# A change to a kernel

A Trainium2 kernel in raw Bass. Each change is traced through the code before it is run; then its result is given, and at the end why.

## The inputs

From the reference program:

~~~python
kernel_name = 'mk_macaron_d4_jaxref_r8_9af52e'
~~~

The reference program's inputs, by name, type and shape:

~~~text
L0_attn_x: float32 [2, 512, 256]
L0_attn_W_xy: float32 [512, 256]
L0_attn_ig_w: float32 [16, 16, 16]
L0_attn_ig_b: float32 [16, 16]
L0_attn_ag_w: float32 [16, 16, 16]
L0_attn_ag_b: float32 [16, 16]
L0_attn_a_param: float32 [256]
L0_attn_conv_w: float32 [4, 256]
L0_attn_conv_b: float32 [256]
L0_attn_W_resid: float32 [256, 256]
L0_ffn_w_gate: float32 [1024, 256]
L0_ffn_w_up: float32 [1024, 256]
L0_ffn_w_down: float32 [256, 1024]
L1_attn_ln_w: float32 [256]
L1_attn_ln_b: float32 [256]
L1_attn_W_in: float32 [256, 768]
L1_attn_b_in: float32 [768]
L1_attn_W_out: float32 [256, 256]
L1_attn_b_out: float32 [256]
L1_ffn_gate_w: float32 [8, 256]
L1_ffn_W: float32 [256, 256]
L1_ffn_atoms: float32 [64, 2048]
L1_ffn_expert_atom_weights: float32 [8, 64]
L1_ffn_importance: float32 [8, 2048]
L1_ffn_mask_idx: int32 [2048]
L2_attn_Wq: float32 [256, 256]
L2_attn_bq: float32 [256]
L2_attn_Wk: float32 [256, 256]
L2_attn_bk: float32 [256]
L2_attn_Wv: float32 [256, 256]
L2_attn_bv: float32 [256]
L2_attn_Wo: float32 [256, 256]
L2_attn_bo: float32 [256]
L2_ffn_Wr: float32 [8, 256]
L2_ffn_Wg: float32 [8, 176, 256]
L2_ffn_Wu: float32 [8, 176, 256]
L2_ffn_Wd: float32 [8, 256, 176]
L2_ffn_Wsg: float32 [352, 256]
L2_ffn_Wsu: float32 [352, 256]
L2_ffn_Wsd: float32 [256, 352]
L3_attn_W_Q: float32 [16, 128, 256]
L3_attn_W_K: float32 [16, 128, 256]
L3_attn_W_V: float32 [16, 128, 256]
L3_attn_W_O: float32 [16, 256, 128]
L3_ffn_weight: float32 [256, 256]
L3_ffn_bias: float32 [256]
~~~

## The kernel

This version passes the check below. Parts that the changes do not touch are left out, as marked.

~~~python
from contextlib import ExitStack
import numpy as np
import concourse.bass as bass
from concourse import mybir
ALU = mybir.AluOpType
ACT = mybir.ActivationFunctionType
AX_X = mybir.AxisListType.X
F32 = mybir.dt.float32
F32R = mybir.dt.float32r
BF16 = mybir.dt.bfloat16
I32 = mybir.dt.int32
U32 = mybir.dt.uint32
# ... lines 13 to 16 left out
TT = T // P
# ... lines 18 to 80 left out
def build(nc, a, out, stop=N_UNITS):
    with ExitStack() as ctx:
# ... lines 83 to 85 left out
        def sem(name):
            if name in REUSED:
                name = REUSED[name][0]
            if name not in sems:
                sems[name] = ctx.enter_context(nc.semaphore(name))
            return sems[name]
# ... lines 92 to 118 left out
        drh = sb("drh", [P, E * 2 * D + 2 * D], F32R)
        with ExitStack() as alias:
            wo_raw = alias.enter_context(nc.sbuf_tensor("wo_raw", [P, H * D], F32))
        drl = sb("drl", [P, E * 2 * D + 2 * D], F32R)
# ... lines 123 to 132 left out
        def f32(ap):
            return ap.bitcast(F32)
# ... lines 135 to 230 left out
        def units_done(eng, k):
            if (k + 1) // 2:
                eng.wait_ge(sem("x_res0"), 4 * ((k + 1) // 2))
# ... lines 234 to 243 left out
        def dr(at, n):
            return drh[:, at:at + n], drl[:, at:at + n]
        LN_AT = {u: u for u in range(N_UNITS)} | {20: 19, 19: 20}
        def dve_stats(v, u, tiles=range(TT)):
            if u >= stop:
                return
            b = u % 2
            if u < 2:
                v.wait_ge(sem(f"x_in{b}"), 16)
            else:
                v.wait_ge(sem(f"x_res{b}"), 4 * (u // 2))
            for i in tiles:
                v.bn_stats(stats[:, b, i, :], x[:, TT * b + i, :]).then_inc(sem("ln_stats"), 1)
            k = LN_AT[u]
            if tiles[-1] < TT - 1:
                return
            for i in range(TT):
                v.wait_ge(sem("ln_stats"), TT * k + i + 1)
                v.bn_aggr(mv[:, b, i, :], stats[:, b, i, :]).then_inc(sem("ln_aggr"), 1)
            v.wait_ge(sem("ln_aggr"), TT * (k + 1))
            if u in NORM_ACT:
                v.tensor_scalar(negm[:, b, :], mv[:, b, :, 0], -1.0, None, ALU.mult).then_inc(sem("ln_negm"), 1)
            v.tensor_scalar(veps[:, b, :], mv[:, b, :, 1], EPS, None, ALU.add).then_inc(sem("ln_veps"), 1)
# ... lines 267 to 277 left out
        def dve_norm(v, u, tiles=range(TT)):
            if u >= stop:
                return
            b = u % 2
            if u in NORM_ACT and not (KIND[u] == LIN1 and tiles[-1] == TT - 1):
                return
            if u not in NORM_ACT:
                v.wait_ge(sem("ln_rstd"), LN_AT[u] + 1)
                if u >= 2:
                    v.wait_ge(sem("ln_T"), 2 * (LN_AT[u - 2] + 1))
                for i in tiles:
                    v.tensor_scalar(xn[:, b, i, :], x[:, TT * b + i, :], mv[:, b, i, 0:1], rstd[:, b, i:i + 1],
                                    ALU.subtract, ALU.mult).then_inc(sem("ln_xn"), 1)
            if KIND[u] == LIN1 and tiles[-1] == TT - 1:
                for i in range(TT):
                    v.wait_ge(sem("ln_xn"), TT * u + i + 1)
                    v.bn_stats(l_st[:, 6 * i:6 * i + 6], xn[:, b, i, :]).then_inc(sem("l_stats"), 1)
                for i in range(TT):
                    v.wait_ge(sem("l_stats"), TT * b + i + 1)
                    v.bn_aggr(l_mv[:, 2 * i:2 * i + 2], l_st[:, 6 * i:6 * i + 6]).then_inc(sem("l_aggr"), 1)
# ... lines 298 to 305 left out
        def dve_ln(v, u):
            dve_stats(v, u)
            dve_norm(v, u)
# ... lines 309 to 362 left out
        def pe_warm(pe, n, bank):
            pe.wait_ge(sem("const_ob"), 1)
            for _ in range(n):
                pe.matmul(ps[:, bank, :], onesb[:, :], onesb[:, :].rearrange("p (o n) -> p o n", o=1).to_broadcast([P, TT, P]),
                          start=True, stop=True, skip_group_check=True)
# ... lines 368 to 436 left out
        def pool_resident(g, name, done_unit=None, pieces=None):
            cols, k = RES[name]
            n, at = cols // k, RES_AT[name]
            dh, dlo = {"wt": (drh, drl), "sh2": (whf, wlf)}.get(name, (rch, rcl))
# ... lines 441 to 514 left out
        def ffn_loop(eng, u, step, first, last):
            n = CHUNKS[KIND[u]]
            first()
# ... lines 518 to 525 left out
        def pe_ffn(pe, u):
# ... lines 527 to 536 left out
            def down(j, p, first=False, final=False):
                pe.wait_ge(sem("ffn_lo"), f0 + 1 + j)
                pe.wait_ge(sem("w_split"), r0 + 1 + j)
                if first:
                    units_done(pe, u)
                for t in range(TT):
                    last = mm3(pe, acc(t), (ffn_hh[:, p, t * P:(t + 1) * P], ffn_hl[:, p, t * P:(t + 1) * P]),
                               w(p, W_DOWN, D), first and t % 2 == 0, final)
# ... lines 545 to 547 left out
            def first():
# ... lines 549 to 553 left out
                down(0, 0, first=True)
# ... lines 555 to 566 left out
            ffn_loop(pe, u, step, first, last)
        def act_ffn(s, u):
# ... lines 569 to 580 left out
            def first():
# ... lines 582 to 588 left out
            ffn_loop(s, u, step, first, last)
        def dve_ffn(v, u):
# ... lines 591 to 604 left out
            def first():
                step(0, 0)
                step(1, 1)
                dve_stats(v, u + 1)
            def last(n):
                dve_norm(v, u + 1)
# ... lines 611 to 614 left out
            ffn_loop(v, u, step, first, last)
# ... lines 616 to 858 left out
        def dve_combine(v, u, part):
            b, m = u % 2, MOE2_AT[u] // 2
            late = u == 17
            for k in range(2):
                a_ = 2 * part + k
                v.wait_ge(sem(f"m_got{a_ % 4}"), 16 * (2 * (2 * m + b) + (1 if late else a_ // 4) + 1))
                if k:
                    v.wait_ge(*since("m_comb", 2 * TT * (2 * m + b) + a_))
                xt = x[:, TT * b + part, :]
                ins = v.scalar_tensor_tensor(out=xt, in0=m_late[:, a_, :] if late else m_gath[:, a_ % 4, :], scalar=m_w[:, b, part, k:k + 1], in1=xt,
                                             op0=ALU.mult, op1=ALU.add)
                ins.then_inc(sem("m_comb"), 1)
                if k:
                    v.wait_ge(*since("m_comb", 2 * TT * (2 * m + b) + a_ + 1))
                    v.sem_inc(sem(f"x_res{b}"), 1)
        def dve_moe2(v, u):
# ... lines 875 to 952 left out
                then(v.tensor_reduce(m_rs, m_ex, AX_X, ALU.add))
                settled()
                then(v.reciprocal(m_ri, m_rs))
                settled()
                then(v.scalar_tensor_tensor(out=m_w, in0=m_ex[:, :, :, 0:2], scalar=0.5,
                                            in1=m_ri.rearrange("p b (i o) -> p b i o", o=1).to_broadcast([P, NB, TT, 2]),
                                            op0=ALU.mult, op1=ALU.mult))
            def x_lo(n):
                v.wait_ge(*since("t_xhi", n + 1))
                if n >= 2:
                    v.wait_ge(*since("t_gu", n - 1))
                v.tensor_tensor(xt_full(xl, n), ps[:, 2 + n % 2, 0:D], f32(xt_full(xh, n)), ALU.subtract)\
                    .then_inc(sem("t_xlo"), 1)
            def h(n):
                v.wait_ge(*since("t_s", n + 1))
                if n >= 2:
                    v.wait_ge(*since("t_hT", n - 1))
                v.tensor_tensor(m_h[:, n % 2, 0:P], m_ts[:, n % 2, 0:P], ps[:, 4 + n % 2, FE:FE + P], ALU.mult)
                def twice(t):
                    return t.rearrange("p (o n) -> p o n", o=1).to_broadcast([P, 2, FE - P])
                v.tensor_tensor(m_h[:, n % 2, P:2 * P].rearrange("p (o n) -> p o n", o=2)[:, :, 0:FE - P],
                                twice(m_ts[:, n % 2, P:FE]), twice(ps[:, 4 + n % 2, FE + P:2 * FE]), ALU.mult)\
                    .then_inc(sem("t_h"), 1)
            def h_lo(n):
                v.wait_ge(*since("t_hhi", n + 1))
                if n >= 2:
                    v.wait_ge(*since("t_down", n - 1))
                v.tensor_tensor(m_hTl[:, n % 2, 0:P], ps[:, 6 + n % 2, 0:P], f32(m_hTh[:, n % 2, 0:P]), ALU.subtract)
                low = m_hTh[HF:P, n % 2, P:2 * P]
                v.tensor_tensor(low, ps[HF:P, 6 + n % 2, P:2 * P], f32(low), ALU.subtract).then_inc(sem("t_hlo"), 1)
            dve_stats(v, u + 1)
            top(0)
            v.memset(m_h[:, :, FE:D], 0.0).then_inc(sem("m_hpad"), 1)
            chunk_h(0, 0)
            index(0)
            chunk_lo(0, 0)
            dve_norm(v, u + 1)
            chunk_h(0, 1)
            chunk_lo(0, 1)
            place(0)
            chunk_h(0, 2)
            chunk_lo(0, 2)
            dve_T(v, u + 1)
            table(0)
            residual(0)
            top(1)
            chunk_h(1, 0)
            index(1)
            chunk_lo(1, 0)
            place(1)
            chunk_h(1, 1)
            chunk_lo(1, 1)
            table(1)
            chunk_h(1, 2)
            chunk_lo(1, 2)
            for n in range(n0 - 1, n0 + N2 + 1):
                if n + 1 < n0 + N2:
                    x_lo(n + 1)
                if n == n0 - 1:
                    residual(1)
                if n == n0 + 4:
                    weights()
                if n0 <= n < n0 + N2:
                    h(n)
                if n == n0 + N2 - 1:
# ... lines 1018 to 1031 stand in the diff
            b, q = u % 2, MOE2_AT[u]
            g.wait_ge(*since("r2_pos", q + 1))
            g.wait_ge(sem("ln_xn"), TT * (u + 1))
            g.wait_ge(sem("m_xzero"), 16 * 8)
            for i in range(TT):
                for k in range(2):
                    c = 2 * i + k
                    g.indirect_dma_start(out=xs[b][:, :],
                                         out_offset=bass.IndirectOffsetOnAxis(ap=m_pos[:, b, c:c + 1], axis=0),
                                         in_=xn[:, b, i, :], in_offset=None).then_inc(sem(f"m_scat{b}"), 16)
        def pool_gather_y(g, u, half):
            b, q = u % 2, MOE2_AT[u]
            if half == 0:
                for p in range(2):
                    last = N2 * (q // 2) + NT * (b + 1)
                    g.wait_ge(*since(f"m_out{p}", 16 * ((last + 1 - p) // 2)))
                if b == 0:
                    g.wait_ge(*since("sh_lo", SH_CH * 2 * (q // 2 + 1)))
            for c in range(TT * half, TT * half + TT):
                if u < 17 and 2 * TT * q + c >= 4:
                    g.wait_ge(*since("m_comb", 2 * TT * q + c - 3))
                g.indirect_dma_start(out=m_late[:, c, :] if u == 17 else m_gath[:, c % 4, :], out_offset=None, in_=ys[b][:, :],
                                     in_offset=bass.IndirectOffsetOnAxis(ap=m_pos[:, b, c:c + 1], axis=0))\
                    .then_inc(sem(f"m_got{c % 4}"), 16)
        def pool_moe2(g, u):
            m = MOE2_AT[u] // 2
# ... lines 1058 to 1063 stand in the diff
            pool_gather_y(g, u, 1)
            pool_ln(g, u + 2)
        def pool_wo3(g):
            for k in range(4):
                at = slice(k * SLOT, (k + 1) * SLOT)
                g.wait_ge(*since("wo_raw", 16 * 4))
                g.tensor_scalar(drh[:, at], wo_raw[:, at], 1.0, 1.0, ALU.mult, ALU.mult).then_inc(sem("wo_hi"), 1)
                g.wait_ge(*since("wo_hi", k + 1))
                g.tensor_tensor(drl[:, at], wo_raw[:, at], f32(drh[:, at]), ALU.subtract).then_inc(sem("wo_lo"), 1)
        def sp_wo3(sp):
            units_done(sp, 16)
            for k in range(4):
                sp.dma_start(wo_raw[:, k * SLOT:(k + 1) * SLOT], a["wo3"][:, k * SLOT:(k + 1) * SLOT])\
                    .then_inc(sem("wo_raw"), 16)
        def sp_moe2(sp, u):
            m = MOE2_AT[u] // 2
            n0 = N2 * m
            def load(n):
                j, b = n % NT, (n - n0) // NT
                if j == 0:
                    sp.wait_ge(*since(f"m_scat{b}", 16 * 2 * TT * (m + 1)))
                    sp.wait_ge(*since("r2_logits", 2 * (m + 1)))
                if n >= 4:
                    sp.wait_ge(*since("t_x", n - 3))
                sp.dma_start(m_xs[:, n % 4, :], xs[b][j * P:(j + 1) * P, :]).then_inc(sem(f"m_in{n % 4}"), 16)
            def store(n):
                j, b = n % NT, (n - n0) // NT
                sp.wait_ge(*since("t_y", n + 1))
                sp.dma_start(ys[b][j * P:(j + 1) * P, :], m_y[:, n % 2, :]).then_inc(sem(f"m_out{n % 2}"), 16)
            for n in range(n0, n0 + 4):
                load(n)
            for n in range(n0, n0 + N2 + 3):
                if n + 4 < n0 + N2:
                    load(n + 4)
                if n - 3 >= n0:
                    store(n - 3)
                if m == 1 and n == n0 + N2:
                    sp.wait_ge(*since("t_x", n0 + N2))
                    sp.wait_ge(sem("x_res0"), 4 * 9)
                    sp.wait_ge(*since("sh_lo", SH_CH * 2 * NB))
                    for p in range(2):
                        sp_chunks(sp, 20, 0, p)
        FFN_UNITS = [u for u in range(N_UNITS) if KIND[u] == FFN0]
        RG_IG, RG_AG, RG_WR = 1024, 1280, 1536
        def pe_rglru(pe, u):
            if u % 2:
                return
            pe.wait_ge(sem("w_split"), RAW0["rglru"] + 2)
            def project(b):
                for m in range(4):
                    mm3c(pe, ps[:, RG_BANKS[b][m], :], [rc(c * 512 + m * P, P) for c in range(DC)],
                         [xT(b, c) for c in range(DC)]).then_inc(sem("rg_xy"), 1)
            def gates(b, c):
                pe.wait_ge(sem("rg_clo"), DC * b + c + 1)
                mm3(pe, ps[:, RG_BANKS[b][c], :], rc(RG_IG + c * P, P), (rg_ch[b][:, c, :], rg_cl[b][:, c, :]), True, True)\
                    .then_inc(sem("rg_gates"), 1)
                pe.wait_ge(sem("rg_gelu"), DC * b + c + 1)
                mm3(pe, ps[:, RG_BANKS[b][DC + c], :], rc(RG_AG + c * P, P), (rg_ch[b][:, c, :], rg_cl[b][:, c, :]),
                    True, True).then_inc(sem("rg_gates"), 1)
            def out(b):
                pe.wait_ge(sem("rg_glo"), DC * (b + 1))
                units_done(pe, u + b)
                for t in range(TT):
                    last = mm3c(pe, acc(t), [(rg_ch[b][:, c, t * P:(t + 1) * P], rg_cl[b][:, c, t * P:(t + 1) * P])
                                             for c in range(DC)], [rc(RG_WR + c * D, D) for c in range(DC)])
                    if t % 2:
# ... lines 1130 to 1141 left out
            pe_warm(pe, 6, 2)
            for name, count, n in (("rg_n", 3, 6), ("rg_m2", 1, 8), ("rg_m2", 2, 8), ("rg_m2", 4, 6), ("rg_in", 2, 8),
                                   ("rg_scan", 2, 6)):
                pe.wait_ge(sem(name), count)
                pe_warm(pe, n, 2)
            out(0)
            for name, count, n in (("rg_in", 4, 4), ("rg_scan", 4, 5)):
                pe.wait_ge(sem(name), count)
                pe_warm(pe, n, 2)
            out(1)
            pe.wait_ge(sem("x_res0"), 8)
            pe_warm(pe, 8, 2)
# ... lines 1154 to 1217 left out
        def dve_rglru(v, u):
# ... lines 1219 to 1267 left out
            dve_stats(v, u + 1)
            conv(0, 0)
            dve_norm(v, u + 1)
# ... lines 1271 to 1291 left out
            dve_stats(v, u + 2)
            dve_norm(v, u + 2)
            dve_residual(v, u + 1, 1.0, [("rg_out", 3), ("rg_out", 4)])
            dve_T(v, u + 2)
        def pe_moe1(pe, u):
# ... lines 1297 to 1302 left out
            def pair(k):
                for t in range(TT):
                    if not isinstance(k, int) or k > 0:
                        pe.wait_ge(sem("moe_acc"), 2 * TT * pairs * m - 2 * TT + 2 * t + 2 + k * 2 * TT)
                    for c in range(DC):
                        at = (c * E + k * 2) * D
                        r = drh[:, bass.ds(at, 2 * D)], drl[:, bass.ds(at, 2 * D)]
                        last = mm3(pe, ps[:, 2 + t, :], xTt(b, c, t), r, c == 0, c == DC - 1)
                    last.then_inc(sem("moe_mm"), 1)
                    if isinstance(k, int) and k == 0 and t == 0:
                        pe_logits_T(pe, u)
            pair(0)
            with pe.Fori(1, pairs) as k:
                pair(k)
            pe.wait_ge(sem("rt_step"), R_OPS * ROUTED.index(u) + 1)
            pe_T(pe, u + 1)
            units_done(pe, u)
            for t in range(TT):
                last = mm3c(pe, acc(t), [xTt(b, c, t) for c in range(DC)],
                            [dr(RES_AT["wt"] + c * D, D) for c in range(DC)])
                if t % 2:
                    last.then_inc(sem("moe_w"), 1)
        def act_moe1(s, u):
            act_router(s, u)
            if u in (10, 11):
                for e in range(4 * (u - 10), 4 * (u - 10) + 4):
                    act_expert_hi(s, 0, e)
            act_norm(s, u + 1)
            act_T(s, u + 1)
        def dve_moe1(v, u):
            b, m = u % 2, MOE_AT[u]
            pairs = E // 2
            dve_router(v, u, 0)
            stats_at = 0 if KIND[min(u + 1, N_UNITS - 1)] == LIN1 else 1
            for k in range(pairs):
                for t in range(TT):
                    v.wait_ge(sem("moe_mm"), TT * pairs * m + TT * k + t + 1)
                    for e in range(2):
                        n = 2 * TT * pairs * m + 2 * (TT * k + t) + e
                        if positive(n):
                            v.wait_ge(sem("moe_acc"), n)
                        xt = x[:, TT * b + t, :]
                        v.scalar_tensor_tensor(out=xt, in0=ps[:, 2 + t, e * D:(e + 1) * D],
                                               scalar=w_moe1[:, t, 2 * k + e:2 * k + e + 1], in1=xt,
                                               op0=ALU.mult, op1=ALU.add).then_inc(sem("moe_acc"), 1)
                    if k == stats_at:
                        dve_stats(v, u + 1, (t,))
                    if k == stats_at + 1:
                        dve_norm(v, u + 1, (t,))
                if k == 2 and KIND[min(u + 1, N_UNITS - 1)] == LIN1:
                    dve_norm2(v, u + 1)
            dve_T(v, u + 1)
            dve_residual(v, u, 0.5, [("moe_w", 2 * m + 1), ("moe_w", 2 * m + 2)])
        def pe_scale3(pe, u):
            b = u % 2
            pe_ready(pe, u)
            pe.wait_ge(sem("q3_ready"), 2)
            if u == 18:
                pe.wait_ge(*since("t_hlo", 2 * N2))
            for t in range(TT):
                n = 0
                for c in range(DC):
                    for half in xTt(b, c, t):
                        last = pe.matmul(acc(t), half, qt[:, c, :], start=(n == 0), stop=(n == 3))
                        n += 1
                if t % 2:
# ... lines 1369 to 1379 stand in the diff
                for p in range(2):
                    n, r = chunk_cols(20, p), RAW0[20] + p
                    s.wait_ge(sem(f"w_raw{p}"), 16 * (RAW0[20] // 2) + 16)
                    s.activation(wh[:, p, 0:n], raw[:, p, 0:n], ACT.Copy).then_inc(sem("w_hi"), 1)
                act_norm(s, 20)
                act_T(s, 20)
            if u == 22:
                act_T(s, 23)
        def dve_bias3(v, u):
            v.wait_ge(sem("const_in"), 16 * CONSTS)
            for t in range(TT):
                xt = x[:, TT * (u % 2) + t, :]
                v.scalar_tensor_tensor(out=xt, in0=bias3[:, :], scalar=0.5, in1=xt, op0=ALU.mult, op1=ALU.add)\
                    .then_inc(sem("f3_bias"), 1)
        def dve_residual3(v, u):
            m = F3_AT[u]
            v.wait_ge(*since("f3_bias", 4 * (m + 1)))
            dve_residual(v, u, 0.5, [("f3_out", 2 * m + 1), ("f3_out", 2 * m + 2)])
        def dve_ffn3(v, u):
            if u == 18:
                dve_bias3(v, 18)
                dve_residual3(v, 18)
                dve_stats(v, 20)
                for p in range(2):
                    n = chunk_cols(20, p)
                    v.wait_ge(sem("w_hi"), RAW0[20] + p + 1)
                    v.tensor_tensor(wl[:, p, 0:n], raw[:, p, 0:n], f32(wh[:, p, 0:n]), ALU.subtract)\
                        .then_inc(sem("w_split"), 1)
                dve_T(v, 20)
            if u >= 22:
                dve_stats(v, u + 1)
                dve_bias3(v, u)
                dve_norm(v, u + 1)
                dve_residual3(v, u)
                dve_T(v, u + 1)
        F3_AT = {u: n for n, u in enumerate(v for v in range(N_UNITS) if KIND[v] == FFN3)}
        L_Q, L_WO = 1024, 1792
        def pool_rsqrt(g, dst, src, n, name):
            g.tensor_tensor(dst, src, nhalf[:, 0:n], ALU.pow).then_inc(sem(name), 1)
        def pe_lin1(pe, u):
            b = u % 2
            pe.wait_ge(sem("w_split"), RAW0["lin1"] + 4)
            pe_ready(pe, u)
            for t in range(TT):
                mm3c(pe, ps[:, 2 + t, :], [xTt(b, c, t) for c in range(DC)], [rc(c * 2 * D, 2 * D) for c in range(DC)])\
                    .then_inc(sem("l_kvmm"), 1)
            for k in range(3):
                if k == 0:
                    units_done(pe, u)
                    pe_warm(pe, 9, 7)
                    pe.wait_ge(sem("l_kv"), TT * b + 3)
                mm3c(pe, ps[:, 2 + k, :], [rc(L_Q + (c * 3 + k) * P, P) for c in range(DC)],
                     [xT(b, c) for c in range(DC)]).then_inc(sem("l_qmm"), 1)
            pe_warm(pe, 5, 7)
            units_done(pe, u)
            pe.wait_ge(sem("l_prod"), TT * (b + 1))
            for c in range(DC):
                for t in range(TT):
                    last = pe.matmul(ps[:, 6, c:c + 1], lin_xn[:, b, t, c * P:(c + 1) * P], ones[:, 0:1],
                                     start=(t == 0), stop=(t == TT - 1))
            last.then_inc(sem("l_sum"), 1)
            pe_T(pe, u + 1)
            pe_warm(pe, 6, 7)
            pe.wait_ge(sem("l_qlo"), DC * (b + 1))
            for t in range(TT):
# ... lines 1445 to 1508 left out
            v.scalar_tensor_tensor(out=lin_qa[:, :], in0=ps[:, 2, :], scalar=lin_cols[:, 4:5], in1=lin_feat[:, 0, :],
                                   op0=ALU.add, op1=ALU.mult).then_inc(sem("l_qf"), 1)
            v.wait_ge(sem("l_qmm"), 3 * b + 2)
            v.scalar_tensor_tensor(out=lin_qb[:, :], in0=ps[:, 3, :], scalar=lin_cols[:, 5:6], in1=lin_feat[:, 1, :],
                                   op0=ALU.add, op1=ALU.mult).then_inc(sem("l_qb"), 1)
            v.wait_ge(sem("l_qf"), 4 * b + 1)
            v.wait_ge(sem("l_qb"), b + 1)
            v.tensor_tensor(lin_qa[:, :], lin_qa[:, :], lin_qb[:, :], ALU.add).then_inc(sem("l_qf"), 1)
            v.wait_ge(sem("l_sum"), b + 1)
            v.tensor_copy(lin_a, ps[:, 6, 0:DC]).then_inc(sem("l_a"), 1)
            v.wait_ge(sem("l_a"), b + 1)
            v.wait_ge(sem("l_qf"), 4 * b + 2)
            v.tensor_scalar(lin_qf[:, 0, :], lin_qa[:, :], lin_a[:, 0:1], None, ALU.mult).then_inc(sem("l_qf"), 1)
            v.wait_ge(sem("l_qmm"), 3 * b + 3)
            v.tensor_scalar(lin_qf[:, 1, :], ps[:, 4, :], lin_cols[:, 6:7], lin_a[:, 1:2], ALU.add, ALU.mult)\
                .then_inc(sem("l_qf"), 1)
            for c in range(DC):
                v.wait_ge(sem("l_qhi"), DC * b + c + 1)
                v.tensor_tensor(lin_ql[:, c, :], lin_qf[:, c, :], f32(lin_qh[:, c, :]), ALU.subtract)\
                    .then_inc(sem("l_qlo"), 1)
            dve_T(v, u + 1)
            v.wait_ge(sem("l_xb"), TT * (b + 1))
            dve_residual(v, u, 1.0, [("l_out", 2 * b + 1), ("l_out", 2 * b + 2)])
        A2_HEADS = {14: 0, 15: H}
        A3_HEADS = {20: 2 * H, 21: 3 * H}
        A2_FILL = {14: 0, 15: 4 + 3 * H}
        A3_FILL = {20: 2 * (4 + 3 * H), 21: 2 * (4 + 3 * H) + 7 * H}
        def pe_scores(pe, n, q, k):
            for i in range(TT):
                if positive(n * TT - TT + max(i, 1) + 1):
                    pe.wait_ge(sem("at_nmx"), n * TT - TT + max(i, 1) + 1)
                bank, at = S_AT[i]
                o = ps[:, bank, at:at + KEYS[i]]
                if isinstance(q(i), tuple):
                    last = mm3(pe, o, q(i), k(KEYS[i]), True, True)
                else:
                    last = pe.matmul(o, q(i), k(KEYS[i]), start=True, stop=True, skip_group_check=True)
                last.then_inc(sem("at_s"), 1)
        def dve_min(v, n, par, p, groups=((0, 1), (2,), (3,))):
            for tiles in groups:
                v.wait_ge(sem("at_s"), tiles[-1] + 1 + n * TT)
                if not isinstance(n, int):
                    v.sem_inc(sem("dve_turn"), 1)
                for i in tiles:
                    bank, at = S_AT[i]
                    v.tensor_tensor_reduce(p[:, par, P_AT[i]:P_AT[i + 1]], ps[:, bank, at:at + KEYS[i]],
                                           maskrow[:, T - KEYS[i]:T], 1.0, -NEG, ALU.add, ALU.min,
                                           h_nmx[:, par, i:i + 1]).then_inc(sem("at_nmx"), 1)
        def act_exp(s, n, par, scale, p, tiles=range(TT)):
            for i in tiles:
                s.wait_ge(sem("at_nmx"), max(i, 1) + 1 + n * TT)
                s.activation(p[:, par, P_AT[i]:P_AT[i + 1]], p[:, par, P_AT[i]:P_AT[i + 1]], ACT.Exp,
                             bias=h_nmx[:, par, i:i + 1], scale=scale, accum_out=h_sum[:, par, i:i + 1])\
                    .then_inc(sem("at_exp"), 1)
        def dve_rinv(v, n, par, parts=(0, 1)):
            for part in parts:
                sl = slice(0, TT - 1) if part == 0 else slice(TT - 1, TT)
                v.wait_ge(sem("at_exp"), TT - 1 + part + n * TT)
                v.reciprocal(h_inv[:, par, sl], h_sum[:, par, sl]).then_inc(sem("at_rinv"), 1)
        def pool_norm(g, n, par, p):
            for i in range(TT):
                if i in (0, TT - 1):
                    g.wait_ge(sem("at_rinv"), (1 if i == 0 else 2) + n * 2)
                    if not isinstance(n, int):
                        g.sem_inc(sem("pool_turn"), 1)
                pp = p[:, par, P_AT[i]:P_AT[i + 1]]
# ... lines 1575 to 1583 stand in the diff
                        at = PT_AT[kb] - PT_AT[blocks[0]] + (i - kb) * P
                        last = pe.transpose(ps[:, banks[f], at:at + P], p[:, par, P_AT[i] + kb * P:P_AT[i] + (kb + 1) * P],
                                            ident[:, :])
                last.then_inc(sem("at_fill"), 1)
        def pe_pv(pe, o, fill, v, pth, ptl, start, stop):
            for kb in range(TT):
                if kb < len(FILLS):
                    pe.wait_ge(sem("at_flo"), fill + kb + 1)
                r = slice(PT_AT[kb], PT_AT[kb + 1])
                last = mm3(pe, o[:, kb * P:T], v(kb), (pth[:, r], ptl[:, r]), start and kb == 0, stop and kb == TT - 1)
            return last
        def act_fill(s, fill, bank, dst, cols=T, **how):
            s.wait_ge(sem("at_fill"), fill + 1)
            func = ACT.Identity if how else ACT.Copy
            s.activation(dst, ps[:, bank, 0:cols], func, **how).then_inc(sem("at_fhi"), 1)
        def dve_fill(v, fill, bank, dst, hi, cols=T, bias=None, scale=None):
            v.wait_ge(sem("at_fhi"), fill + 1)
            if scale is not None:
                ins = v.scalar_tensor_tensor(out=dst, in0=ps[:, bank, 0:cols], scalar=scale, in1=f32(hi),
                                             op0=ALU.mult, op1=ALU.subtract)
            elif bias is None:
                ins = v.tensor_tensor(dst, ps[:, bank, 0:cols], f32(hi), ALU.subtract)
            else:
                ins = v.scalar_tensor_tensor(out=dst, in0=ps[:, bank, 0:cols], scalar=bias, in1=f32(hi),
                                             op0=ALU.add, op1=ALU.subtract)
            ins.then_inc(sem("at_flo"), 1)
        def pt_cols(f):
            return PT_AT[FILLS[f][0]], PT_AT[FILLS[f][-1] + 1]
        def a2_v(kb, j):
            lo = slice(j * P, j * P + P)
            return drh[:, kb * 8 * VS:(kb + 1) * 8 * VS][:, lo], drl[:, kb * 8 * VS:(kb + 1) * 8 * VS][:, lo]
        def a2_vslot(hi, kb):
            return (drh if hi else drl)[:, kb * 8 * VS:(kb + 1) * 8 * VS].rearrange("p (h n) -> p h n", h=8)[:, :, 0:HD2]
        def pe_att2(pe, u):
            b, n0, f0 = u % 2, A2_HEADS[u], A2_FILL[u]
            pe.wait_ge(sem("w_split"), RAW0["att2"] + 4)
            pe_ready(pe, u)
            for f in range(4):
                if f == 3:
                    pe_fill_start(pe, f0 + 1)
                at = (f % 2) * 512 + (f // 2) * P
                mm3c(pe, ps[:, f % 3, :], [rc(at + c * D, P) for c in range(DC)], [xT(b, c) for c in range(DC)])\
                    .then_inc(sem("at_fill"), 1)
            if u == 14:
                pe.wait_ge(*since("t_hlo", N2))
            else:
                units_done(pe, u)
            for t in range(TT):
                last = mm3c(pe, acc(t), [xTt(b, c, t) for c in range(DC)], [rc(1024 + c * D, D) for c in range(DC)])
                if t % 2:
                    last.then_inc(sem("a2_v"), 1)
            def scores(h):
                if h == 1:
                    pe.wait_ge(sem("a2_second"), 16 * 6 * (b + 1))
                else:
                    pe.wait_ge(sem(f"a2_stack{h % 2}"), 16 * 6 * ((n0 + h) // 2 + 1 - (h % 2) * (b + 1)))
                pe_scores(pe, n0 + h,
                          lambda i: a2_sq[0:3 * HD2, h % 2, i * P:(i + 1) * P], lambda n: a2_sk[0:3 * HD2, h % 2, 0:n])
            pe_warm(pe, 5, 3)
            scores(0)
            def context(h):
                if h % 8 == 0:
                    pe.wait_ge(sem("a2_vlo"), TT * (2 * b + h // 8 + 1))
                pe_pv(pe, ps[:, 6 + h // 8, :], f0 + 4 + 3 * h, lambda kb: a2_v(kb, h % 8), a2_pth, a2_ptl,
                      h % 8 == 0, h % 8 == 7).then_inc(sem("a2_pv"), 1)
            for h in range(H):
# ... lines 1650 to 1654 left out
                else:
                    pe_warm(pe, 9, 0)
                pe_transpose_p(pe, n0 + h, h % 2, a2_p, [0, 1, 2], [f - 2, f - 1, f] if h else [f0 + 4, f0 + 2, f0 + 3])
# ... lines 1658 to 1665 left out
        def act_att2(s, u):
# ... lines 1667 to 1671 left out
            s.wait_ge(sem("a2_vzero"), 6)
# ... lines 1673 to 1700 left out
        def dve_att2(v, u):
# ... lines 1702 to 1716 left out
            v.wait_ge(sem("a2_vzero"), 6)
# ... lines 1718 to 1722 left out
            for h in range(H):
                if u == 14 and h in (1, 2, 5, 6):
                    dve_combine(v, 13, (1, 2, 5, 6).index(h))
                if 7 <= h < 7 + TT:
                    dve_stats(v, u + 1, (h - 7,))
                if 12 <= h < 12 + TT:
                    dve_norm(v, u + 1, (h - 12,))
# ... lines 1730 to 1790 left out
            for dst, parts in ((a2_sq, (a2_qh, a2_qh, a2_ql)), (a2_sk, (a2_kh, a2_kl, a2_kh))):
                for k, src in enumerate(parts):
                    eng.dma_start(f32(dst[k * HD2:(k + 1) * HD2, h % 2, :]), f32(src[rows, h // 8, :]))\
                        .then_inc(sem(signal), 16)
        V_FILLS, BODY = 2, 14
        SIDE = {20: 19}
        def pair_fills(last):
            names = [("v", 0, 0), ("v", 0, 1)]
            for hh in range(2):
                if not (last and hh == 1):
                    names += [("q", hh, 0), ("k", hh, 0)]
                names += [("p", hh, f) for f in range(3)] + [("z", hh, 0)]
            banks = [1, 2, 0, 1, 2, 0, 1, 2] + ([0, 1, 0, 2] if last else [0, 1, 0, 1, 2, 0])
            seen = {2: -2, 0: -1, 1: -3}
            out_ = {}
            for place, (name, bank) in enumerate(zip(names, banks)):
                out_[name] = (place, bank, seen[bank])
                seen[bank] = place
            return out_
        def pe_att3(pe, u):
            b, n0, f0, r0 = u % 2, A3_HEADS[u], A3_FILL[u], RAW0[u]
            side = SIDE.get(u)
            def fill(base, place, bank, earlier):
                pe_fill_start(pe, base + earlier + 1)
            def qk(hh, banks, starts):
                for k in range(2):
                    pe_fill_start(pe, starts[k])
                    at = k * 2 * D + hh * P
                    mm3c(pe, ps[:, banks[k], :], [w(0, at + c * 2 * P) for c in range(DC)],
                         [xT(b, c) for c in range(DC)]).then_inc(sem("at_fill"), 1)
            def scores(n, fill_done):
                pe.wait_ge(sem("at_flo"), fill_done)
                pe_scores(pe, n, lambda i: (a3_qh[:, i * P:(i + 1) * P], a3_ql[:, i * P:(i + 1) * P]),
                          lambda k: (a3_kh[:, 0:k], a3_kl[:, 0:k]))
            def out_head(h, done, start=False, final=False):
                pe.wait_ge(sem("at_flo"), done)
                r = drh[:, bass.ds(h * D, D)], drl[:, bass.ds(h * D, D)]
                for t in range(TT):
                    last = mm3(pe, acc(t), (a3_zh[:, t * P:(t + 1) * P], a3_zl[:, t * P:(t + 1) * P]), r,
                               start and t % 2 == 0, final)
                    if final and t % 2:
                        last.then_inc(sem("a3_out"), 1)
            def pair(r, first=False, last=False):
                fills = pair_fills(last)
                base = f0 + 2 + r * BODY
                n = r * 2 + n0
                at = {k: base + v[0] for k, v in fills.items()}
                starts = {k: base + v[2] + 1 for k, v in fills.items()}
                bank = {k: v[1] for k, v in fills.items()}
                pe.wait_ge(sem("w_split"), r0 + 2 + r * 2)
                for f in range(2):
                    pe_fill_start(pe, starts["v", 0, f])
                    for t in (2 * f, 2 * f + 1):
                        m = mm3c(pe, ps[:, bank["v", 0, f], (t % 2) * D:(t % 2 + 1) * D], [xTt(b, c, t) for c in range(DC)],
                                 [w(1, c * 2 * P, 2 * P) for c in range(DC)])
                    m.then_inc(sem("at_fill"), 1)
                for hh in range(2):
                    done = last and hh == 1
                    if not done:
                        if hh == 1:
                            pe.wait_ge(sem("w_split"), r0 + 3 + r * 2)
                        qk(1 - hh, [bank["q", hh, 0], bank["k", hh, 0]], [starts["q", hh, 0], starts["k", hh, 0]])
                    if side and first and hh == 1:
                        pe_T(pe, side)
                    if first and hh == 0 and not side:
                        units_done(pe, u)
# ... lines 1857 to 1863 stand in the diff
                        scores(n + (hh + 1), at["k", hh, 0] + 1)
                    if side and first and hh == 1:
                        units_done(pe, u)
                        out_head(0, at["z", 0, 0] + 1, start=True)
                    pe_fill_start(pe, starts["z", hh, 0])
                    pe_pv(pe, ps[:, bank["z", hh, 0], :], at["p", hh, 0],
                          lambda kb: (a3_vh[:, kb, hh * P:(hh + 1) * P], a3_vl[:, kb, hh * P:(hh + 1) * P]),
                          a3_pth, a3_ptl, True, True).then_inc(sem("at_fill"), 1)
                return at
            pe_ready(pe, u)
            pe.wait_ge(sem("w_split"), r0 + 1)
            pe.wait_ge(*since("wo_lo", 4))
            qk(0, [2, 0], [f0 - 1, f0])
            scores(n0, f0 + 2)
            pair(0, first=True)
            with pe.Fori(1, H // 2 - 1) as r:
                pair(r)
            at = pair(H // 2 - 1, last=True)
            pe.wait_ge(sem("at_flo"), f0 + 7 * H - 1)
            pe_T(pe, u + 1)
            out_head(H - 1, at["z", 1, 0] + 1, final=True)
        def act_att3(s, u):
            b, n0, f0 = u % 2, A3_HEADS[u], A3_FILL[u]
            def pair(r, last=False, first=False):
                fills = pair_fills(last)
                base, n = f0 + 2 + r * BODY, r * 2 + n0
                def one(key, dst, cols=T, **how):
                    act_fill(s, base + fills[key][0], fills[key][1], dst, cols, **how)
                for f in range(2):
                    one(("v", 0, f), a3_vh[:, 2 * f:2 * f + 2, :].rearrange("p t n -> p (t n)"))
                for hh in range(2):
                    done = last and hh == 1
                    if not done:
                        one(("q", hh, 0), a3_qh[:, :], scale=-SCALE3)
                        one(("k", hh, 0), a3_kh[:, :])
                    if u in SIDE and first and hh == 1:
                        act_T(s, SIDE[u])
                    for f in range(3):
                        lo, hi = pt_cols(f)
                        one(("p", hh, f), a3_pth[:, lo:hi], hi - lo)
                    if not done:
                        act_exp(s, n + (hh + 1), 1 - hh, -1.0, a3_p)
                    one(("z", hh, 0), a3_zh[:, :])
                    if u in SIDE and first and hh == 0:
                        act_norm(s, SIDE[u])
            act_fill(s, f0, 2, a3_qh[:, :], scale=-SCALE3)
            act_fill(s, f0 + 1, 0, a3_kh[:, :])
            act_exp(s, n0, 0, -1.0, a3_p)
            pair(0, first=True)
            with s.Fori(1, H // 2 - 1) as r:
                pair(r)
            pair(H // 2 - 1, last=True)
            act_T(s, u + 1)
        def dve_att3(v, u):
            b, n0, f0 = u % 2, A3_HEADS[u], A3_FILL[u]
            side = SIDE.get(u)
            def pair(r, last=False, first=False):
                fills = pair_fills(last)
                base, n = f0 + 2 + r * BODY, r * 2 + n0
                def one(key, dst, src, cols=T, scale=None):
                    dve_fill(v, base + fills[key][0], fills[key][1], dst, src, cols, scale=scale)
                for f in range(2):
                    one(("v", 0, f), a3_vl[:, 2 * f:2 * f + 2, :].rearrange("p t n -> p (t n)"),
                        a3_vh[:, 2 * f:2 * f + 2, :].rearrange("p t n -> p (t n)"))
                for hh in range(2):
                    done = last and hh == 1
                    if side and first and hh == 0:
                        dve_combine(v, 17, 2)
                    if not done:
                        one(("q", hh, 0), a3_ql[:, :], a3_qh[:, :], scale=-SCALE3)
                    if side and first and hh == 0:
                        dve_combine(v, 17, 3)
                    if not done:
                        one(("k", hh, 0), a3_kl[:, :], a3_kh[:, :])
                    if side and first and hh == 1:
                        dve_bias3(v, side)
                        dve_T(v, side)
# ... lines 1941 to 1943 left out
                    if side and first and hh == 1:
                        dve_residual3(v, side)
                    if not done:
                        dve_min(v, n + (hh + 1), 1 - hh, a3_p)
                        if side and first and hh == 0:
                            dve_stats(v, side)
                        dve_rinv(v, n + (hh + 1), 1 - hh)
                    one(("z", hh, 0), a3_zl[:, :], a3_zh[:, :])
                    if first and hh == (1 if side else 0):
                        dve_stats(v, u + 1)
# ... lines 1954 to 1956 left out
            if side:
                dve_combine(v, 17, 0)
                dve_combine(v, 17, 1)
            dve_rinv(v, n0, 0)
            pair(0, first=True)
            with v.Fori(1, H // 2 - 1) as r:
                pair(r)
            dve_norm(v, u + 1)
# ... lines 1965 to 1967 left out
        def pool_att3(g, u):
            n0 = A3_HEADS[u]
            def pair(r, last=False, first=False):
                for hh in range(2):
# ... lines 1972 to 1974 left out
                    if u in SIDE and first and hh == 0:
                        pool_ln(g, SIDE[u])
                if first:
                    pool_ln(g, u + 1)
            pair(0, first=True)
# ... lines 1980 to 2013 left out
        def sp_zero_x(sp):
            sp.wait_ge(sem("m_zeros"), 1)
            for b in range(NB):
                for k in range(4):
                    sp.dma_start(xs[b].rearrange("(p r) d -> p (r d)", p=P)[:, k * 960:(k + 1) * 960], f32(drh[:, 0:960]))\
# ... lines 2019 to 2054 left out
        def delta_quarter(q):
# ... lines 2056 to 2058 left out
            return src, drh[:, at:at + 4 * D].rearrange("p (e r) -> p e r", e=4), \
                drl[:, at:at + 4 * D].rearrange("p (e r) -> p e r", e=4)
# ... lines 2061 to 2221 left out
        def pool_start(g):
# ... lines 2223 to 2225 left out
            g.memset(f32(drh[:, 0:960]), 0.0).then_inc(sem("m_zeros"), 1)
# ... lines 2227 to 2493 left out
~~~

## The check

Each version is built for the chip and then run in the instruction-level simulator with its race detector on. The run must end, and the outputs must be finite and agree with the reference within bounds. A version can fail by a data race, a semaphore race, a deadlock, NaN or inf, wrong values, a read of memory that it has not written, or a refusal by the build. The simulator fills memory that was never written with NaN and refuses most reads of bytes that still belong to an earlier tile.

## Change 1, to the kernel above

~~~diff
--- before.py
+++ after.py
@@ -1018,14 +1018,11 @@
                     dve_T(v, u + 2)
                 if n0 <= n - 1:
                     h_lo(n - 1)
-                if m == 0 and 6 <= n - n0 < 12:
-                    k = n - n0 - 6
-                    v.memset(f32((drh, drl)[k % 2][:, (k // 2) * 1536:(k // 2 + 1) * 1536]), 0.0).then_inc(sem("a2_vzero"), 1)
                 late = n - (n0 + NT)
-                if 4 <= late < 4 + TT:
-                    dve_combine(v, u, late - 4)
-                if 8 <= late < 8 + TT:
-                    dve_stats(v, u + 2, (late - 8,))
+                if 5 <= late < 5 + TT:
+                    dve_combine(v, u, late - 5)
+                if 9 <= late < 11:
+                    dve_stats(v, u + 2, (2 * late - 18, 2 * late - 17))
                 if 12 <= late < 14:
                     dve_norm(v, u + 2, (2 * late - 24, 2 * late - 23))
         def pool_scatter_x(g, u):
@@ -1058,6 +1055,9 @@
             pool_ln(g, u + 1)
             pool_scatter_x(g, u)
             pool_scatter_x(g, u + 1)
+            if m == 0:
+                for k in range(6):
+                    g.memset(f32((drh, drl)[k % 2][:, (k // 2) * 1536:(k // 2 + 1) * 1536]), 0.0).then_inc(sem("a2_vzero"), 1)
             if m == 1:
                 pool_wo3(g)
             pool_gather_y(g, u, 0)
@@ -1369,11 +1369,19 @@
                     last.then_inc(sem("f3_out"), 1)
         def pe_ffn3(pe, u):
             if u == 18:
+                pe_warm(pe, 8, 3)
+                pe.wait_ge(sem("x_res0"), 4 * 10)
+                pe_warm(pe, 13, 3)
                 pe_T(pe, 20)
+                pe_warm(pe, 6, 3)
             if u >= 22:
+                if u == 23:
+                    pe_warm(pe, 6, 3)
                 pe_ready(pe, u)
                 units_done(pe, u)
                 pe_scale3(pe, u)
+                if u == 22:
+                    pe_warm(pe, 8, 3)
                 pe_T(pe, u + 1)
         def act_ffn3(s, u):
             if u == 18:
@@ -1575,9 +1583,11 @@
                 g.tensor_scalar(pp, pp, h_inv[:, par, i:i + 1], 1.0, ALU.mult, ALU.mult).then_inc(sem("at_norm"), 1)
         def pe_fill_start(pe, earlier):
             pe.wait_ge(sem("at_flo"), earlier)
-        def pe_transpose_p(pe, n, par, p, banks, earlier):
+        def pe_transpose_p(pe, n, par, p, banks, earlier, warm=0):
             pe.wait_ge(sem("at_norm"), TT + n * TT)
             for f, blocks in enumerate(FILLS):
+                if warm and f == 1:
+                    pe_warm(pe, warm, 7)
                 pe_fill_start(pe, earlier[f])
                 for kb in blocks:
                     for i in range(kb, TT):
@@ -1857,7 +1867,7 @@
                     if not first or (hh == 1 and not side):
                         out_head(r * 2 + (hh - 1), (base if hh == 0 else at["z", 0, 0] + 1), start=first)
                     pe_transpose_p(pe, n + hh, hh, a3_p, [bank["p", hh, f] for f in range(3)],
-                                   [starts["p", hh, f] for f in range(3)])
+                                   [starts["p", hh, f] for f in range(3)], 11 if side and first and hh == 0 else 0)
                     if side and first and hh == 1:
                         pe_scale3(pe, side)
                     if not done:
~~~

### Trace

**Step 1. The hunks.**
- `dve_moe2`: six zeroing memsets of `drh`/`drl` (`a2_vzero`) leave the Vector queue. `dve_combine` moves from late 4..7 to late 5..8. `dve_stats(u + 2)` goes from one tile at late 8..11 to two tiles at late 9 and 10.
- `pool_moe2`: the six memsets run on Pool for m == 0, after both scatters and before `pool_gather_y(g, u, 0)`.
- `pe_ffn3`: `pe_warm` into bank 3 around `pe_T(20)` with a wait `x_res0 >= 40`; further warms of bank 3 for units 22 and 23.
- `pe_transpose_p`: a `warm` argument, filling bank 7 before f == 1.
- `pe_att3`: passes 11 only for `side and first and hh == 0`, so unit 20 only.

**Step 2. Loop arithmetic in `dve_moe2`.** `xs` is viewed as 128 × 3840 floats. With D = 256 that is 1920 rows, so NT = 15 and N2 = 30. The loop reaches n = n0+30, so late reaches 15. Combine: late 5,6,7,8 gives parts 0,1,2,3. Stats: late 9 gives `(0, 1)`, late 10 gives `(2, 3)`. Norm: late 12 and 13 are unchanged. No tile is missed or repeated.

**Step 3. Are the stats read too early?** For u+2 = 14, `dve_stats` waits `x_res0 >= 28`. The four increments for unit 12 come from parts 0..3, the last at late 8, each after a wait on `m_comb`. Late 9 therefore finds the count met by work already issued on the same queue. With tiles `(0, 1)`, `tiles[-1] < TT - 1` is 1 < 3 and returns; with `(2, 3)` it goes on to the aggregates, which wait `TT * k + i + 1`. Four `ln_stats` increments per unit, as before.

**Step 4. Could the shifted combine jam Pool, SP and Vector?** Part 0 needs `m_got0` and `m_got1` from gather half 0. That gather waits `m_out0 >= 16*8` and `m_out1 >= 16*7` when q = 0: last = 15, (16)//2 = 8, (15)//2 = 7, the stores of n = 0..14. When Vector reaches late 5 (n = 20) it has issued `h(20)` and `h_lo(19)`, further ahead than before. Gather c = 4 waits `m_comb` 1, which part 0 gives. Stats now end at late 10 rather than 11, so the rstd for unit 14 is not delayed behind the norm at late 12. No new cycle arises.

**Step 5. Who may still read `drh`/`drl` when Pool zeroes them?** The old place sat behind many `t_*` waits; the new one sits behind those of `pool_scatter_x`, none of them a `t_*` wait. The ranges are 3 × 1536 = 4608 columns, the full width E*2*D + 2*D.
- `sp_zero_x` reads `drh[:, 0:960]`: closed by `g.wait_ge(sem("m_xzero"), 16 * 8)`.
- `pe_moe1(11)` reads experts and `wt`, the last read being the `dr(RES_AT["wt"] ...)` products that raise `moe_w`. `dve_residual(v, u, 0.5, [("moe_w", ...)])` waits for them before `dve_stats(13)` in the next unit. Unit 13's xn comes after those statistics, and Pool waits `ln_xn >= TT * 14 = 56`. TensorE matmuls complete in program order, as the Trainium skill's TensorE page states, so the final count covers all reads.
- `pe_moe2` is not printed, so another read of `drh` there cannot be ruled out. The printed map puts `sh2` in `whf/wlf` and other residents apart from `wt` in `rch/rcl`, which shows none.

**Step 6. Consumers of the zeros.** `act_att2` and `dve_att2` both have `wait_ge(sem("a2_vzero"), 6)`. All six increments now come from Pool and each sits on its memset, so count 6 needs every memset. The GPSIMD page warns that consecutive Pool instructions are no barrier between cores. Here no Pool instruction reads the zeros. `drl` shares its address with the freed `wo_raw`, but `sp_wo3` waits `units_done(sp, 16)`, past both att2 units. Memset of an `f32(...)` view of SBUF on Pool is already used in `pool_start`.

**Step 7. Which banks does `acc` use?** In `pe_att3` the fills rotate over banks 0..2 and scores have their own banks while `acc` stays open; att2 context uses 6 and 7, and `pe_scale3(18)` waits `t_hlo`, whose reader uses 6 + n%2. This points to `acc` = banks 6 and 7. So the new bank 7 warm needs the readers of unit 18's `acc` finished.

**Step 8. Bank 7 in att3(20), hh == 0.** The last printed reader is `dve_residual3(18)`. PE now waits `x_res0 >= 40`; units 0,2,..,18 give ten times four, so all four residual tiles are read. The next `acc` group is opened by `pe_scale3(pe, side)` at hh == 1, later on PE. A warm with `start=True` clears bits of bank 7 only, where no sum is open. The argument is 0 in the `Fori` body and in att2.

**Step 9. Bank 3 in unit 18.** The moe2 reader printed here is `x_lo`, `ps[:, 2 + n % 2, 0:D]`, after `t_xhi`; PE must have it before the gate products, and PE waited `t_hlo >= 2*N2` for `pe_scale3(18)`. Could the six warms after `pe_T(20)` overwrite transposes still being read? The body of `pe_T` is left out. At the end of att3, `at_flo >= f0 + 7*H - 1` frees banks 0 and 1 but not the last z in 2, immediately before `pe_T`, which points to banks 0 and 1. That is an inference.

**Step 10. Bank 3 in units 22 and 23.** The last scores of att3(21) are read by `dve_min`; PE then waited `at_norm` and later `at_flo`, both downstream of `at_nmx`. The score read is finished. No `acc` sum is in bank 3.

**Step 11. Can the wait for 40 deadlock?** `pe_T(20)` already needs xn of unit 20, whose stats wait `x_res0 >= 40`. The added wait asks for nothing that the transpose did not need; the residual on Vector depends on `f3_out` from the earlier `pe_scale3(18)`. `onesb` is covered by `const_ob` inside `pe_warm`.

**Step 12. Weighing.** No printed line leads to a failure. The riskiest new access is Pool's zeroing of `drh`/`drl`, closed by `g.wait_ge(sem("ln_xn"), TT * (u + 1))` and the `moe_w` chain; next is the bank 7 warm, closed by `x_res0 >= 40`. What remains is the unseen `pe_T` banks and `pe_moe2`, where a data race would show. The forecast is a pass.

Verdict before the run: it passes the check (chance of passing: 85 in 100).

### Result

The version passed the check. It also gave the right result on a Trainium2 chip.

## Why change 1 passed

A near version deadlocked:

~~~text
DeadlockException: Deadlock detected!
simulate(): machine quiescent with 7 timeline(s) still parked — deadlock:
  Core 0: DVE waits for an instruction of its own.
  The program has branches, so an instruction said to be still to come may never run.
  Core 0: DVE is stuck at I-15491 (BNStats, kernel.py:256): x_res0 (Sem111) is 26 and must be >= 28. DVE I-15509 (EventSemaphore, just before kernel.py:256) would add 1, but comes 12 instructions after this wait, on the same engine; 21 more instructions would add to it.
[cut]
~~~

From that version to this one:

~~~diff
--- before.py
+++ after.py
@@ -1022,8 +1022,8 @@
                 if 5 <= late < 5 + TT:
                     dve_combine(v, u, late - 5)
-                if 6 <= late < 6 + TT:
-                    dve_stats(v, u + 2, (late - 6,))
-                if 11 <= late < 13:
-                    dve_norm(v, u + 2, (2 * late - 22, 2 * late - 21))
+                if 9 <= late < 11:
+                    dve_stats(v, u + 2, (2 * late - 18, 2 * late - 17))
+                if 12 <= late < 14:
+                    dve_norm(v, u + 2, (2 * late - 24, 2 * late - 23))
         def pool_scatter_x(g, u):
             b, q = u % 2, MOE2_AT[u]
~~~

The fragile place is how `dve_stats(v, u + 2, ...)` sits against `dve_combine` on the one Vector queue. `dve_stats` waits for the whole unit whichever tiles it is given: `v.wait_ge(sem(f"x_res{b}"), 4 * (u // 2))`, so 28 for unit 14. Units 0 to 10 leave `x_res0` at 24, and each `dve_combine` of unit 12 adds one by `v.sem_inc(sem(f"x_res{b}"), 1)`. Parts 0 to 3 run at late 5 to 8.

The near version had `if 6 <= late < 6 + TT`. At late 6 only parts 0 and 1 had been issued, so the count was 24 + 2 = 26. The message says exactly that: "is 26 and must be >= 28", with the missing increment later on DVE itself. An engine blocked on its own later instruction never moves.

Here `if 9 <= late < 11` puts the first statistics after part 3 at late 8, when the count reaches 28. Tiles `(0, 1)` and `(2, 3)` cover all four, and the norm at late 12 follows the aggregates. The deciding rule is in-order issue within the code, confirmed by the message.

The trace in hindsight. The forecast was right. Step 3 decided it: it found the wait of 28 and the last of unit 12's four increments at late 8, before the statistics at late 9. The near version's stop at 26 confirms that this order matters. Step 7 (banks of `acc`), step 9 (banks of `pe_T`) and step 10 (banks of the scores) rested on left-out lines, and step 5 left `pe_moe2` unseen. The pass settles those doubts for the simulator's race detector; the correct chip result agrees but does not by itself prove the ordering. The trace ranked Pool's zeroing of `drh`/`drl` as the riskiest access; the `ln_xn` wait of 56 with the `moe_w` chain covers the reads of `pe_moe1`, and the `m_xzero` wait covers those of `sp_zero_x`.

To carry over. When per-tile work is moved within an unrolled loop on one engine, check whether its wait asks for the whole unit's count, and add up the increments that the same engine has issued by that trip.
